# A change to a kernel

A Trainium2 kernel in raw Bass. Each change is traced through the code before it is run; then its result is given, and at the end why.

## The inputs

From the reference program:

~~~python
kernel_name = 'mk_perceiver_d2_seqx_r2_9d626f'
~~~

The reference program's inputs, by name, type and shape:

~~~text
x: float32 [8, 64, 512]
ctx_1024: float32 [8, 1601, 512]
mask_BxS2_bk0: bool [8, 1601]
L0_xattn_wq: float32 [512, 512]
L0_xattn_bq: float32 [512]
L0_xattn_wk: float32 [512, 512]
L0_xattn_bk: float32 [512]
L0_xattn_wv: float32 [512, 512]
L0_xattn_bv: float32 [512]
L0_xattn_wo: float32 [512, 512]
L0_xattn_bo: float32 [512]
L0_attn_Wq: float32 [16, 32, 32]
L0_attn_Wp: float32 [512, 512]
L0_attn_bp: float32 [512]
L0_ffn_gate_w: float32 [64, 512]
L0_ffn_gate_bias: float32 [64]
L0_ffn_Wg: float32 [64, 352, 512]
L0_ffn_Wu: float32 [64, 352, 512]
L0_ffn_Wd: float32 [64, 512, 352]
L0_ffn_Sg: float32 [704, 512]
L0_ffn_Su: float32 [704, 512]
L0_ffn_Sd: float32 [512, 704]
L1_xattn_Wq: float32 [512, 512]
L1_xattn_bq: float32 [512]
L1_xattn_Wkv: float32 [512, 1024]
L1_xattn_bkv: float32 [1024]
L1_xattn_Wo: float32 [512, 512]
L1_xattn_bo: float32 [512]
L1_attn_Wq: float32 [512, 512]
L1_attn_Wk: float32 [512, 512]
L1_attn_Wv: float32 [512, 512]
L1_attn_Wo: float32 [512, 512]
L1_attn_bo: float32 [512]
L1_ffn_rhs: float32 [512, 512]
~~~

## The kernel

This version passes the check below. Parts that the changes do not touch are left out, as marked.

~~~python
from contextlib import ExitStack
import numpy as np
import concourse.bass as bass
from concourse import mybir
F32 = mybir.dt.float32
F32R = mybir.dt.float32r
BF16 = mybir.dt.bfloat16
I32 = mybir.dt.int32
U32 = mybir.dt.uint32
U8 = mybir.dt.uint8
ALU = mybir.AluOpType
ACT = mybir.ActivationFunctionType
AX = mybir.AxisListType
RMAX = bass.bass_isa.ReduceOp.max
P = 128
B, S1, D, S2 = 8, 64, 512, 1601
T = B * S1
NT = T // P
NC = D // P
H, HD = 16, 32
NP = H // 2
E, I, TOPK, NG, TG = 64, 352, 8, 8, 4
NE = E + 2
MAXT = (T * TOPK + E * (P - 1)) // P
NBUF = 4
NCOL = -(-MAXT // NBUF) * NBUF
IJ = [(0, 128), (128, 128), (256, 96)]
KC = [(0, 384), (384, 384), (768, 384), (1152, 449)]
KW = [384, 384, 384, 512]
KN = [384, 384, 384, 450]
KT_N = 13
WGU3_AT = 11384
EPS = 1e-5
NEG = -1e30
ROUND = 12582912.0
# ... lines 36 to 42 stand in the diff
            return ctx.enter_context(nc.sbuf_tensor(name, shape, dt))
        def sem(name):
            return ctx.enter_context(nc.semaphore(name))
        x = sb("x", [P, NT, D])
        xnT = sb("xnT", [P, NC, T])
        zT = xnT[:, :, :].rearrange("p (jj h) t -> p jj h t", jj=2)
        qbd = sb("qbd", [P, NC, B, P])
        z = sb("z", [P, 2, NP, HD])
        ident = sb("ident", [P, P])
        causal = sb("causal", [P, S1])
        halfmask = sb("halfmask", [P, 2])
        bias_c = sb("bias_c", [P, 4, NC])
        bias_r = sb("bias_r", [P, D])
        vbias = sb("vbias", [P, D])
        gbias = sb("gbias", [P, E])
        wbd = sb("wbd", [P, NC, P])
        wsmall = sb("wsmall", [P, NC, HD])
        gatew = sb("gatew", [P, NC, E])
        st = sb("st", [P, NT, 6])
        mv = sb("mv", [P, NT, 2])
        rstd = sb("rstd", [P, NT])
        neg_half = sb("neg_half", [P, NT])
        smx = sb("smx", [P, 2, 16])
        ssum = sb("ssum", [P, 16])
# ... lines 67 to 69 left out
        R0 = sb("R0", [P, 13400])
        S_N = 14200 + NT * D + 4 * NC * D
        with nc.sbuf_tensor("S", [P, S_N], F32) as S:
# ... lines 73 to 75 left out
        slot_at = lambda i: 14200 + NT * D + i * NC * D
        square = lambda v, at, n: v[:, at:at + n * D].rearrange("p (t d) -> p t d", d=D)
# ... lines 78 to 80 left out
        class Arena:
            def __init__(self, region, at=0):
                self.region, self.at = region, at
            def view(self, *dims):
                n = int(np.prod(dims))
                v = self.region[:, self.at:self.at + n]
                self.at += n
                if len(dims) == 1:
                    return v
                names = "abcd"[:len(dims)]
                return v.rearrange(f"p ({' '.join(names)}) -> p {' '.join(names)}",
                                   **{k: d for k, d in zip(names, dims)})
        m = Arena(R1)
        kT = m.view(NC, T)
        v64 = m.view(NT, D)
        s64 = [m.view(NP, 2, S1) for _ in range(2)]
        pT64 = m.view(NP, P)
        ctx0 = m.view(NC, T)
        flat = lambda v: v.rearrange("p a b -> p (a b)")
        m = Arena(R0)
        wgu = [m.view(NC, 2, I) for _ in range(2)]
        wgu.append(Arena(qbd[:, :, :, :].rearrange("p a b c -> p (a b c)")).view(NC, 2, I))
        wgu.append(Arena(R1, WGU3_AT).view(NC, 2, I))
        wdn = [m.view(3, D) for _ in range(3)]
        idle = Arena(flat(xnT[:, :, :]))
        wdn.append(idle.view(3, D))
        xgT = [m.view(NC, P), idle.view(NC, P)]
        xg = [xn[:, k, :] for k in range(NBUF)]
        yrow = [x[:, k, :] for k in range(NBUF)]
# ... lines 110 to 115 left out
        assert m.at <= 13400, m.at
        m = Arena(R1)
# ... lines 118 to 120 left out
        zero512 = m.view(D)
# ... lines 122 to 139 left out
        wnorm = m.view(NT)
        wk = m.view(NT * 8)
        slk = m.view(NT * 8)
        sdiv = m.view(NT * 8)
        smod = m.view(NT * 8)
        tokv = m.view(NT * 8)
        cnt = m.view(E)
        ntile = m.view(E)
        cum = m.view(E)
        base = m.view(E)
        cmp64 = m.view(E)
        oneA = [m.view(8, P) for _ in range(2)]
        eqB = m.view(8, NCOL)
        twoB = [m.view(8, 2, NCOL) for _ in range(2)]
        assert m.at <= 14200, m.at
        iotap = sb("iotap", [P, 1])
        pad_row = sb("pad_row", [P, 1])
        tok_id = sb("tok_id", [P, NT])
        idx_tab = sb("idx_tab", [P, NCOL], I32)
        w_tab = sb("w_tab", [P, NCOL])
        gcol = sb("gcol", [P, NBUF], I32)
        scol = sb("scol", [P, NBUF], I32)
        eot = sb("eot", [P, 2])
        eot_row = sb("eot_row", [1, P], I32)
# ... lines 164 to 169 stand in the diff
            return [region[:, at + NC * k0:at + NC * (k0 + w)].rearrange("p (c k) -> p c k", c=NC)
                    for (k0, _), w in zip(KC, KW)]
        SP = KT_N * P
        ctx_raw, ctx_lo, ctx_hi = chunks(R1, 0), chunks(S_r, 0), chunks(S_r, NC * SP)
        assert WGU3_AT >= NC * (SP + KC[3][0]) and WGU3_AT + NC * 2 * I <= 14200
        qraw, qzero = (R1[:, 2 * NC * SP + i * P:2 * NC * SP + (i + 1) * P] for i in range(2))
        kh = [[sb(f"kh{i}{half}", [P, KN[3]], F32R) for half in "hl"] for i in range(2)]
        qb = [[sb(f"qb{i}{half}", [P, P], F32R) for half in "hl"] for i in range(2)]
        wkv_hi, wkv_lo = ([square(S_r, slot_at(i), NC) for i in ii] for ii in ((0, 2), (1, 3)))
        m = Arena(R0, 13400 - NC * D)
        wq1 = m.view(NC, D)
        pTx = [S[:, 14200 + i * 4 * P:14200 + (i + 1) * 4 * P].rearrange("p (a b) -> p a b", a=4) for i in range(2)]
        mx4 = sb("mx4", [P, 2, 4])
        nmx = sb("nmx", [P, 2])
        rsx = sb("rsx", [P, 2])
        rix = sb("rix", [P, 2])
        m = Arena(R0)
        rhs = m.view(NC, D)
        rabs = m.view(D)
        rscale = m.view(D)
        lscale = m.view(NT)
        linv = m.view(NT)
        rtmp = m.view(NC, D)
        rq = m.view(NC, D // 2).bitcast(BF16)
        lq = m.view(NC, T // 2).bitcast(BF16)
        ld_x = sem("ld_x"); ld_l0kv = sem("ld_l0kv"); ld_l0v = sem("ld_l0v"); ld_l0q = sem("ld_l0q"); ld_l0o = sem("ld_l0o")
        ld_bias = sem("ld_bias"); ld_small = sem("ld_small"); ld_p = sem("ld_p"); ld_boa = sem("ld_boa")
        ld_gate = sem("ld_gate"); ld_sh = sem("ld_sh"); ld_l1q = sem("ld_l1q"); ld_l1o = sem("ld_l1o")
        ld_l1a = sem("ld_l1a"); ld_l1ao = sem("ld_l1ao"); ld_bo1 = sem("ld_bo1"); ld_boa1 = sem("ld_boa1")
        ld_rhs = sem("ld_rhs"); ld_wkv = sem("ld_wkv"); ld_vb1 = sem("ld_vb1")
        consts = sem("consts"); pool_seq = sem("pool_seq"); dve_seq = sem("dve_seq")
        mv_ready = sem("mv_ready"); rstd_ready = sem("rstd_ready"); xn_ready = sem("xn_ready"); xt_made = sem("xt_made"); xT_ready = sem("xT_ready")
        xb_ready = sem("xb_ready"); q_made = sem("q_made"); q_ready = sem("q_ready")
        k_made = sem("k_made"); k_ready = sem("k_ready"); v_made = sem("v_made"); v_ready = sem("v_ready")
        sc_made = sem("sc_made"); sm_ready = sem("sm_ready"); p_ready = sem("p_ready")
        pt_made = sem("pt_made"); pt_act = sem("pt_act"); pt_dve = sem("pt_dve"); pv_made = sem("pv_made")
        z_ready = sem("z_ready"); zt_made = sem("zt_made"); zt_ready = sem("zt_ready")
        pj_made = sem("pj_made"); x_ready = sem("x_ready")
        wbd_ready = sem("wbd_ready"); zpad_set = sem("zpad_set"); rix_ready = sem("rix_ready"); dve_x = sem("dve_x")
        dve_seq3 = sem("dve_seq3"); dve_seq4 = sem("dve_seq4"); pool_seq4 = sem("pool_seq4")
        ff_x = sem("ff_x"); ff_y = sem("ff_y")
        lg_made = sem("lg_made"); lg_exp = sem("lg_exp"); sel_ready = sem("sel_ready"); rank_made = sem("rank_made")
        ab_ready = sem("ab_ready"); tab_made = sem("tab_made"); eot_ready = sem("eot_ready")
        eot_made = sem("eot_made"); tables = sem("tables"); rows_out = sem("rows_out"); acc_out = sem("acc_out")
        sh_g = sem("sh_g"); sh_u = sem("sh_u"); sh_silu = sem("sh_silu"); sh_h = sem("sh_h")
        sh_t = sem("sh_t"); sh_ht = sem("sh_ht"); sh_d = sem("sh_d"); sh_y = sem("sh_y")
# ... lines 216 to 222 stand in the diff
        w_hi = sem("w_hi"); w_lo = sem("w_lo"); hi_ready = sem("hi_ready"); lo_ready = sem("lo_ready"); lo0_ready = sem("lo0_ready")
        pads_set = sem("pads_set"); kx_made = sem("kx_made"); kh_ready = sem("kh_ready"); kl_ready = sem("kl_ready"); vx_made = sem("vx_made"); vx_ready = sem("vx_ready")
        q_taken = sem("q_taken"); qh_set = sem("qh_set"); ql_ready = sem("ql_ready"); sx_made = sem("sx_made"); sx_read = sem("sx_read"); sx_max = sem("sx_max")
        px_ready = sem("px_ready"); ptx_made = sem("ptx_made"); ptx_act = sem("ptx_act"); ptx_dve = sem("ptx_dve")
        pvx_part = sem("pvx_part"); zx_ready = sem("zx_ready")
        ztx_made = sem("ztx_made"); ztx_ready = sem("ztx_ready"); xx_ready = sem("xx_ready")
        rq_ready = sem("rq_ready"); lq_made = sem("lq_made"); lq_ready = sem("lq_ready")
        ff_made = sem("ff_made"); rabs_ready = sem("rabs_ready"); rmax_ready = sem("rmax_ready"); out_done = sem("out_done")
        pj1_made = sem("pj1_made")
        class Chain:
            def __init__(self, eng, s):
                self.eng, self.s, self.n = eng, s, 0
            def __call__(self, ins):
                ins.then_inc(self.s, 1)
                self.n += 1
                self.eng.wait_ge(self.s, self.n)
        def count(eng, value):
            return value if isinstance(value, int) else eng.snap(eng.to_reg(value))
        def ln_dve(dve, link, n):
            for t in range(NT):
                last = nc.vector.bn_stats(st[:, t, :], x[:, t, :])
            link(last)
            for t in range(NT):
                last = nc.vector.bn_aggr(mv[:, t, :], st[:, t, :])
            link(last)
            nc.vector.tensor_scalar(rstd[:, :], mv[:, :, 1], EPS, None, ALU.add).then_inc(mv_ready, 1)
# ... lines 249 to 273 left out
        def q_dve(dve, L, bias, bank=4):
            for dc in range(NC):
                dve.wait_ge(q_made, NC * L + dc + 1)
                src = PS[:, bank + dc, :].rearrange("p (b q) -> p b q", b=B)
                for h in range(2):
                    dst = qbd[:, dc, :, h * S1:(h + 1) * S1]
                    if bias is None:
                        last = nc.vector.tensor_scalar(dst, src, halfmask[:, h:h + 1], None, ALU.mult)
                    else:
                        last = nc.vector.tensor_scalar(dst, src, bias_c[:, bias, dc:dc + 1], halfmask[:, h:h + 1],
                                                       ALU.add, ALU.mult)
                last.then_inc(q_ready, 1)
        def att_pe(pe, L, wo):
# ... lines 287 to 301 left out
            for t in range(NT):
# ... lines 303 to 313 left out
                for m in range(NP):
                    for par in range(2):
                        v0 = (2 * (m % 4) + m // 4) * 64
                        last = nc.tensor.matmul(PS[:, 6 + par, m * 64:(m + 1) * 64],
                                                pT64[64 * par:64 * par + 64, m, :],
                                                v64[64 * par:64 * par + 64, t, v0:v0 + 64],
# ... lines 320 to 356 left out
        def att_dve(dve, link, L, masked, between=()):
            def pre(t):
# ... lines 359 to 361 left out
                if masked:
                    link(nc.vector.tensor_tensor(s, src, causal[:, :].unsqueeze(1).unsqueeze(1)
                                                 .to_broadcast([P, NP, 2, S1]), ALU.add))
# ... lines 365 to 370 left out
            for t in range(NT):
# ... lines 372 to 375 left out
                link(nc.vector.tensor_reduce(ssum[:, :].rearrange("p (a b) -> p a b", a=NP), s64[t % 2],
                                             AX.X, ALU.add))
# ... lines 378 to 393 left out
                nc.vector.tensor_tensor(x[:, t, :], x[:, t, :], PS[:, 5, :], ALU.add).then_inc(x_ready, 1)
            dve.wait_ge(x_ready, (L + 1) * NT)
        XB = [1, 2, 4]
        def add_out_bias(pool, n, after):
            pool.wait_ge(xn_ready, NT * after)
            nc.gpsimd.tensor_tensor(x[:, :, :], x[:, :, :],
                                    bias_r[:, :].unsqueeze(1).to_broadcast([P, NT, D]), ALU.add).then_inc(xb_ready, 1)
        with nc.Block() as block:
            @block.sync
            def _(sp):
# ... lines 404 to 408 left out
                sp.dma_start(vbias[:, :], a["l0_bv"].to_broadcast([P, D])).then_inc(ld_bias, 16)
                sp.dma_start(slot[0][:, :, :], a["l0_wq"]).then_inc(ld_l0q, 16)
                sp.dma_start(bias_r[:, :], a["l0_bo"].to_broadcast([P, D])).then_inc(ld_bias, 16)
                sp.dma_start(slot[3][:, :, :], a["l0_wo"]).then_inc(ld_l0o, 16)
                sp.dma_start(wsmall[:, :, :], a["l0a_wq"]).then_inc(ld_small, 16)
                sp.dma_start(gatew[:, :, :], a["gate_w"]).then_inc(ld_gate, 16)
                sp.dma_start(gbias[:, :], a["gate_b"].to_broadcast([P, E])).then_inc(ld_gate, 16)
                for k in range(2):
                    sp.dma_start(wgu[k], a["w_gu"][E + k]).then_inc(ld_sh, 16)
                    sp.dma_start(wdn[k][:, 0:2, :], a["w_dna"][E + k]).then_inc(ld_sh, 16)
                    sp.dma_start(wdn[k][0:96, 2, :], a["w_dnb"][E + k]).then_inc(ld_sh, 16)
                sp.wait_ge(k_made, NC)
                sp.dma_start(slot[1][:, :, :], a["l0a_wp"]).then_inc(ld_p, 16)
                sp.wait_ge(xb_ready, 1)
                sp.dma_start(bias_r[:, :], a["l0a_bp"].to_broadcast([P, D])).then_inc(ld_boa, 16)
                sp.wait_ge(v_ready, NT)
                sp.dma_start(vbias[:, :], a["l1_bv"].to_broadcast([P, D])).then_inc(ld_vb1, 16)
                sp.dma_start(mask8[:, :], a["mask"][0:1, :].to_broadcast([P, S2])).then_inc(mask_ld, 16)
                for i in range(2):
                    sp.wait_ge(pj_made, NT * (2 - i))
                    sp.dma_start(slot[1 + 2 * i][:, :, :], a["l1_wkv"][:, :, i * D:(i + 1) * D]).then_inc(ld_wkv, 16)
                sp.wait_ge(consts, 1)
                sp.wait_ge(xn_ready, 3 * NT)
# ... lines 432 to 440 stand in the diff
                link(nc.gpsimd.memset(neg_half[:, :], -0.5))
                link(nc.gpsimd.memset(ident[:, :], 0.0))
                link(nc.gpsimd.affine_select(out=ident[:, :], in_=ident[:, :], compare_op=ALU.not_equal, fill=1.0,
                                             base=0, pattern=[[-1, P]], channel_multiplier=1))
                link(nc.gpsimd.memset(causal[:, :], 0.0))
                for h in range(2):
                    r = slice(64 * h, 64 * h + 64)
                    link(nc.gpsimd.affine_select(out=causal[r, :], in_=causal[r, :], compare_op=ALU.is_ge, fill=NEG,
                                                 base=0, pattern=[[-1, S1]], channel_multiplier=1))
                for g in range(4):
                    r = slice(32 * g, 32 * g + 32)
                    link(nc.gpsimd.memset(halfmask[r, 0:1], 1.0 - g % 2))
                    link(nc.gpsimd.memset(halfmask[r, 1:2], float(g % 2)))
                link(nc.gpsimd.memset(wbd[:, :, :], 0.0))
                link(nc.gpsimd.iota(iotap[:, :], [[0, 1]], base=0, channel_multiplier=1,
                                    allow_small_or_imprecise_dtypes=True))
                link(nc.gpsimd.iota(pad_row[:, :], [[0, 1]], base=T, channel_multiplier=1,
                                    allow_small_or_imprecise_dtypes=True))
                link(nc.gpsimd.iota(tok_id[:, :], [[P, NT]], base=-T, channel_multiplier=1,
                                    allow_small_or_imprecise_dtypes=True))
                nc.gpsimd.memset(eot[:, :], 0.0).then_inc(consts, 1)
                ln_pool(pool, 0)
                pool.wait_ge(ld_small, 16)
# ... lines 464 to 480 left out
                nc.gpsimd.memset(zero512, 0.0).then_inc(zpad_set, 1)
            @block.tensor
            def _(pe):
# ... lines 484 to 537 left out
                def shared_out(k):
# ... lines 539 to 542 left out
                    for j, (i0, n) in enumerate(IJ):
# ... lines 544 to 548 left out
                    for j, (i0, n) in enumerate(IJ):
# ... lines 550 to 624 left out
            def _(dve):
# ... lines 626 to 629 left out
                for t in range(NT):
                    dve.wait_ge(v_made, t + 1)
                    nc.vector.tensor_tensor(v64[:, t, :], PS[:, 4 + t, :], vbias[:, :], ALU.add).then_inc(v_ready, 1)
# ... lines 633 to 655 left out
                def shared_add(t):
                    dve.wait_ge(sh_d, 2 * t + 2)
                    nc.vector.tensor_tensor(x[:, t, :], x[:, t, :], PS[:, 7, :], ALU.add).then_inc(sh_y, 1)
# ... lines 659 to 662 left out
                link(nc.vector.tensor_scalar(fl(scores), fl(scores), 1.0, None, ALU.add))
                link(nc.vector.reciprocal(fl(scores), fl(scores)))
                link(nc.vector.tensor_tensor(choice, scores, gbias[:, :].unsqueeze(1).to_broadcast([P, NT, E]), ALU.add))
# ... lines 666 to 669 left out
                link(nc.vector.tensor_tensor(gsum, srt[:, :, :, 0], srt[:, :, :, 1], ALU.add))
# ... lines 671 to 696 left out
                nc.vector.tensor_reduce(sel, eq.rearrange("p a k e -> p a e k"), AX.X, ALU.add).then_inc(sel_ready, 1)
# ... lines 698 to 702 left out
                link(nc.vector.tensor_reduce(wsum, tmp64, AX.X, ALU.add))
                link(nc.vector.tensor_scalar(wsum, wsum, 1e-20, None, ALU.add))
# ... lines 705 to 708 left out
                link(nc.vector.tensor_reduce(wk, eqtf, AX.X, ALU.add))
# ... lines 710 to 712 left out
                for j in range(1, T // P):
                    link(nc.vector.scalar_tensor_tensor(out=ntile, in0=cnt, scalar=float(j * P), in1=ntile,
                                                        op0=ALU.is_gt, op1=ALU.add))
                link(nc.vector.memset(base, 0.0))
                link(nc.vector.tensor_tensor_scan(cum, ntile, base, 0.0, ALU.add, ALU.add))
                link(nc.vector.tensor_tensor(base, cum, ntile, ALU.subtract))
                link(nc.vector.tensor_scalar(base, base, float(P), None, ALU.mult))
                link(nc.vector.tensor_tensor(slotm, PS[:, 0, 0:NT * E].rearrange("p (a b) -> p a b", a=NT),
                                             base.unsqueeze(1).to_broadcast([P, NT, E]), ALU.add))
                link(nc.vector.tensor_scalar(cmp64, cum, iotap[:, 0:1], None, ALU.is_le))
                link(nc.vector.tensor_reduce(eot[:, 0:1], cmp64, AX.X, ALU.add))
# ... lines 724 to 728 left out
                link(nc.vector.tensor_reduce(slk, eqtf, AX.X, ALU.add))
                link(nc.vector.tensor_scalar(sdiv, slk, 1.0 / P, -63.5 / P, ALU.mult, ALU.add))
                link(nc.vector.tensor_scalar(sdiv, sdiv, ROUND, None, ALU.add))
                link(nc.vector.tensor_scalar(sdiv, sdiv, -ROUND, None, ALU.add))
                link(nc.vector.scalar_tensor_tensor(out=smod, in0=sdiv, scalar=-float(P), in1=slk,
                                                    op0=ALU.mult, op1=ALU.add))
# ... lines 735 to 747 left out
                                            smod[:, k8].unsqueeze(2).to_broadcast([P, 8, P]), ALU.is_equal)
                    link(nc.vector.tensor_tensor(eqB, iota128[:, 0:NCOL].unsqueeze(1).to_broadcast([P, 8, NCOL]),
                                                 sdiv[:, k8].unsqueeze(2).to_broadcast([P, 8, NCOL]), ALU.is_equal))
                    nc.vector.tensor_tensor(twoB[t % 2][:, :, 0, :], eqB,
                                            tokv[:, k8].unsqueeze(2).to_broadcast([P, 8, NCOL]), ALU.mult)
                    nc.vector.tensor_tensor(twoB[t % 2][:, :, 1, :], eqB,
                                            wk[:, k8].unsqueeze(2).to_broadcast([P, 8, NCOL]),
                                            ALU.mult).then_inc(ab_ready, 1)
                dve.wait_ge(eot_made, 1)
                nc.vector.tensor_copy(eot_row[:, :], PS[0:1, 0, 0:P])
                link(nc.vector.tensor_scalar(wsum[:, 0:1], cum[:, E - 1:E], 1.0 / NBUF, 0.5 - 0.5 / NBUF,
                                             ALU.mult, ALU.add))
                link(nc.vector.tensor_scalar(wsum[:, 0:1], wsum[:, 0:1], ROUND, None, ALU.add))
                link(nc.vector.tensor_scalar(wsum[:, 0:1], wsum[:, 0:1], -ROUND - 2.0, None, ALU.add))
                nc.vector.tensor_copy(n_iter[:, :], wsum[0:1, 0:1])
                dve.wait_ge(tab_made, NT)
                nc.vector.tensor_scalar(idx_tab[:, :], PS[:, 1, 0:NCOL], pad_row[:, 0:1], None, ALU.add)
                nc.vector.tensor_copy(w_tab[:, :], PS[:, 1, NCOL:2 * NCOL]).then_inc(tables, 1)
                shared_add(3)
                dve.wait_ge(tables, 1)
                dve.wait_ge(sh_y, NT)
        def iterations(eng):
            return eng.value_load(n_iter[0:1, 0:1], min_val=T * TOPK // P // NBUF - 2, max_val=NCOL // NBUF - 2) + 2
        def tile_before(r, k):
# ... lines 772 to 784 stand in the diff
        SLOTS = [[[words(slot) for slot in step] for step in half] for half in SLOTS]
        PRE = [words(text) for text in PRE]
        PRE_MADE = [w for part in PRE for w in part if w[0] != "s"]
        MADE = [[w for step in half for slot in step for w in slot if w[0] != "s"] for half in SLOTS]
        AT = [sum(len(q) for q in MADE[:dc]) for dc in range(4)]
        GROUPS = [(dc, w) for dc in range(4) for w in MADE[dc]]
        assert len(GROUPS) % 2 == 0 and PRE_MADE[-2:] == MADE[3][-2:] and len(PRE_MADE) == len(MADE[3])
        KTS = [[kt for kt in range(KT_N) if kt // 4 == tg] for tg in range(4)]
        rows = lambda kt: min(P, S2 - kt * P)
        plan = lambda b, dc: PRE_MADE if isinstance(b, int) and b < 0 else MADE[dc]
        group_of = lambda b, dc, w: AT[dc] + plan(b, dc).index(w)
        bank_of = lambda b, dc, w: 6 + group_of(b, dc, w) % 2
        chunk_of = lambda w: w[1] if w[0] == "k" else min(w[1] // 3, 3)
        key_half = lambda b, dc: 4 * b + dc + 1
        value_unit = lambda b, dc: 2 * b + (2 if dc == 3 else 1)
        def xattn_sync(sp):
            def load_ctx(b, bv):
                for c, (k0, n) in enumerate(KC):
                    sp.wait_ge(kx_made, 4 * (4 * b - 1) + c + 1)
                    sp.dma_start(ctx_raw[c][:, :, 0:n],
                                 a["ctxT"][bv, :, :, k0:k0 + n].rearrange("e p c k -> (e p) c k")
                                 ).then_inc(ctx_ld[c], 16)
            sp.wait_ge(mask_set, 1)
            sp.dma_start(mask8[:, :], a["mask"][1:2, :].to_broadcast([P, S2])).then_inc(mask_ld, 16)
            load_ctx(1, slice(1, 2))
            with sp.Fori(2, B) as b:
                sp.wait_ge(ld_l1q, 16)
                sp.wait_ge(mask_set, b)
                sp.dma_start(mask8[:, :], a["mask"][bass.ds(b, 1), :].to_broadcast([P, S2])).then_inc(mask_ld, 16)
                load_ctx(b, bass.ds(b, 1))
# ... lines 815 to 822 left out
            sp.dma_start(bias_r[:, :], a["l1a_bo"].to_broadcast([P, D])).then_inc(ld_boa1, 16)
# ... lines 824 to 830 left out
        def xattn_pool(pool):
# ... lines 832 to 836 left out
            def take_q(b, dc, bv):
                hi, lo = qb[dc % 2]
                nc.gpsimd.tensor_copy(qraw[:, :].unsqueeze(1) if not isinstance(bv, int) else qraw[:, :],
                                      qbd[:, dc, bv, :]).then_inc(q_taken, 1)
                pool.wait_ge(q_taken, 4 * b + dc + 1)
                nc.gpsimd.tensor_tensor(hi[:, :], qraw[:, :], qzero[:, :], ALU.add).then_inc(qh_set, 1)
# ... lines 843 to 855 left out
            with pool.Fori(1, B) as b:
                pool.wait_ge(q_ready, 3 * NC)
                pool.wait_ge(sx_made, 32 * b - 8)
                take_q(b, 0, bass.ds(b, 1))
                for c in range(4):
                    ctx_rest(b, c)
                for dc in (1, 2, 3):
                    pool.wait_ge(sx_made, 32 * b + 8 * (dc - 1))
                    take_q(b, dc, bass.ds(b, 1))
        def xattn_pe(pe):
            def group(b, dc, w):
                kind, i = w
                at, bank, made = group_of(b, dc, w), bank_of(b, dc, w), plan(b, dc)
# ... lines 869 to 876 left out
                if not (made is PRE_MADE and made.index(w) < 2):
                    dc2, (kind2, i2) = (dc, made[made.index(w) - 2]) if made is PRE_MADE else GROUPS[at - 2]
                    b2 = b if at >= 2 else b - 1
# ... lines 880 to 883 left out
                if kind == "k":
# ... lines 885 to 893 left out
                else:
                    f0, k0 = (0 if dc == 3 else 256), i * P - KC[need][0]
                    for cc in range(NC):
                        for w3, x3 in ((wkv_hi, ctx_hi), (wkv_hi, ctx_lo), (wkv_lo, ctx_hi)):
                            last = nc.tensor.matmul(PS[:, bank, 0:256], x3[need][:, cc, k0:k0 + P],
# ... lines 899 to 902 left out
            def score(b, dc, c):
# ... lines 904 to 907 left out
                if not (isinstance(b, int) and b < 0 and c == 0):
                    pe.wait_ge(sx_read, 8 * h + 2 * c)
                (qh, ql), (kh_, kl_) = qb[(dc + 1) % 2], kh[c % 2]
                for q3, k3 in ((qh, kh_), (qh, kl_), (ql, kh_)):
                    for p in range(2):
                        r = 64 * p
                        last = nc.tensor.matmul(PS[:, p, 0:n], q3[r:r + 64, :], k3[r:r + 64, 0:n],
                                                start=(q3 is qh and k3 is kh_), stop=(q3 is ql))
# ... lines 916 to 922 left out
            def turn_p(b, dc, p, tg):
                if tg == 0:
                    pe.wait_ge(px_ready, 2 * (4 * b + dc) + p + 1)
                for i, kt in enumerate(KTS[tg]):
# ... lines 927 to 930 left out
            def pv(b, dc, p, tg):
# ... lines 932 to 937 left out
                for i, kt in enumerate(KTS[tg]):
# ... lines 939 to 1006 left out
        def xattn_act(act):
# ... lines 1008 to 1021 left out
            def half(b, dc, bv, more=True):
                h = 4 * b + dc
                fetch = dc == 2 and not isinstance(b, int)
# ... lines 1025 to 1059 left out
            with act.Fori(0, B - 1) as b:
                for dc in range(4):
                    half(b, dc, bass.ds(S1 * b, S1))
            for dc in range(3):
                half(B - 1, dc, slice(T - S1, T))
            half(B - 1, 3, slice(T - S1, T), more=False)
        def xattn_dve(dve):
            link = Chain(dve, dve_seq3)
            seq = dve_x
            def v_out(b, dc, i):
                n, hf = rows(i), 0 if dc == 3 else 1
                dve.wait_ge(vx_made, KT_N * value_unit(b, dc) + i + 1)
                nc.vector.tensor_tensor(vx[hf][0:n, i, :], PS[0:n, bank_of(b, dc, ("v", i)), 0:256],
                                        vbias[0:n, hf * 256:hf * 256 + 256], ALU.add).then_inc(vx_ready, 1)
            def key_low(b, dc, c):
# ... lines 1075 to 1077 left out
                nc.vector.scalar_tensor_tensor(out=lo[:, 0:n], in0=PS[:, bank_of(b, dc, ("k", c)), 0:n],
                                               scalar=bias_c[:, 3, f:f + 1], in1=hi[:, 0:n].bitcast(F32),
                                               op0=ALU.add, op1=ALU.subtract).then_inc(kl_ready, 1)
            def masked(b, dc, c):
                h, (k0, n) = key_half(b, dc), KC[c]
                for p in range(2):
# ... lines 1084 to 1086 left out
                    nc.vector.tensor_tensor_reduce(out=sx[2 * ((dc + 1) % 2) + p][:, k0:k0 + n], in0=PS[:, p, 0:n],
                                                   in1=maskadd[:, k0:k0 + n], scale=1.0, scalar=-3e38, op0=ALU.add,
# ... lines 1089 to 1102 left out
            def project_out(t):
                dve.wait_ge(xb_ready, 3)
                dve.wait_ge(pj1_made, t + 1)
                nc.vector.tensor_tensor(x[:, t, :], x[:, t, :], PS[:, 6 + t % 2, :], ALU.add).then_inc(xx_ready, 1)
# ... lines 1107 to 1121 left out
                        nc.vector.tensor_copy(pTx[1][0:n, :, :].rearrange("p a b -> p (a b)")[:, 0:w],
                                              PS[0:n, 3, 0:w]).then_inc(ptx_dve, 1)
                        for w in share[1 + tg // 2]:
                            token(b, dc, w)
                        if not more and tg == 1:
                            project_out(p)
                        if not more and tg == 3 and p == 1:
                            project_out(2)
                    dve.wait_ge(rix_ready, n2 + 1)
                    dve.wait_ge(pvx_part, 4 * n2 + 4)
                    for q in range(2):
                        r = slice(64 * q, 64 * q + 64)
                        ins = nc.vector.tensor_scalar(z[r, hf, j, :], PS[r, 4, q * HD:(q + 1) * HD],
                                                      rix[r, p:p + 1], None, ALU.mult)
                    ins.then_inc(zx_ready, 1)
                    for w in share[3]:
                        token(b, dc, w)
            nc.vector.memset(rix[:, :], 0.0).then_inc(zx_ready, 1)
            for c in (2, 3):
                n = KC[c][1]
                dve.wait_ge(hi_ready, c + 1)
                nc.vector.tensor_tensor(ctx_lo[c][:, :, 0:n], ctx_raw[c][:, :, 0:n],
                                        ctx_hi[c][:, :, 0:n].bitcast(F32), ALU.subtract).then_inc(lo0_ready, 1)
            set_mask(1)
# ... lines 1146 to 1152 stand in the diff
            for w in PRE[1]:
                token(-1, 3, w)
            with dve.Fori(0, B - 1) as b:
                for dc in range(4):
                    half(b, dc)
            for dc in range(3):
                half(B - 1, dc)
            half(B - 1, 3, more=False)
            project_out(NT - 1)
            dve.wait_ge(xx_ready, NT)
        with nc.Block() as block:
            @block.sync
            def _(sp):
                def load(r, k):
                    i = NBUF * r + k
                    e = sp.value_load(eot_row[0:1, column(r, k)], min_val=0, max_val=E - 1)
                    ev = bass.ds(e, 1)
                    if not isinstance(r, int):
                        sp.wait_ge(u_made, i - NBUF + 1)
                    sp.dma_start(wgu[k].rearrange("p c g i -> p (c g i)"),
                                 a["w_gu2"][ev, :, :].rearrange("e p n -> (e p) n")).then_inc(w_gu[k], 16)
                    if not isinstance(r, int):
                        sp.wait_ge(y_made, i - NBUF + 1)
                    sp.dma_start(wdn[k][:, 0:2, :].rearrange("p c n -> p (c n)"),
                                 a["w_dna2"][ev, :, :].rearrange("e p n -> (e p) n")).then_inc(w_dn[k], 16)
                    sp.dma_start(wdn[k][0:96, 2, :],
                                 a["w_dnb"][ev, :, :].rearrange("e p n -> (e p) n")).then_inc(w_dn[k], 16)
                n = iterations(sp)
# ... lines 1181 to 1187 stand in the diff
                for c, (k0, w) in enumerate(KC):
                    sp.dma_start(ctx_raw[c][:, :, 0:w], a["ctxT"][0, :, :, k0:k0 + w]).then_inc(ctx_ld[c], 16)
# ... lines 1190 to 1197 stand in the diff
                def gather(r, k):
                    i = NBUF * r + k
                    pool.wait_ge(tables, 1)
                    if not (isinstance(r, int) and r == 0):
                        pool.wait_ge(xg_made, i - NBUF + 1)
                    nc.gpsimd.tensor_copy(gcol[:, k:k + 1], idx_tab[:, column(r, k)]).then_inc(gcol_set, 1)
                    col_set = count(pool, i + 1)
                    pool.wait_ge(tables, 1)
                    pool.wait_ge(gcol_set, col_set)
                    pool.indirect_dma_start(out=xg[k], out_offset=None, in_=xrow,
                                            in_offset=bass.IndirectOffsetOnAxis(ap=gcol[:, k:k + 1], axis=0)
# ... lines 1209 to 1224 stand in the diff
                for i in range(2):
                    rest(wkv_lo[i], slot[1 + 2 * i], wkv_hi[i], w_lo, w_hi, i + 1)
                for k in range(NBUF):
                    gather(1, k)
                    scatter(0, k)
                with pool.Fori(2, n) as r:
                    for k in range(NBUF):
                        gather(r, k)
                        scatter(r - 1, k)
                for k in range(NBUF):
                    scatter(n - 1, k)
                    if k in (1, 2):
                        ctx_rest(0, k - 1)
                pool.wait_ge(hi_ready, 4)
                xattn_pool(pool)
            @block.tensor
            def _(pe):
                def after_first(r, k):
                    return not (isinstance(r, int) and r == 0 and k == 0)
                def rows_t(r, k):
                    pe.wait_ge(xg_loaded[k], 16 * (r + 1))
                    if after_first(r, k):
                        pe.wait_ge(xg_ready, NBUF * r + k)
# ... lines 1248 to 1250 left out
                def gate_up(r, k, gu):
                    i = NBUF * r + k
                    if gu == 0:
                        pe.wait_ge(xg_ready, i + 1)
# ... lines 1255 to 1261 left out
                def hidden_t(r, k):
# ... lines 1263 to 1266 left out
                    for j, (i0, w) in enumerate(IJ):
                        last = nc.tensor.transpose(PS[0:w, 2, j * P:(j + 1) * P], hid[:, i0:i0 + w], ident[:, :])
                    last.then_inc(ht_made, 1)
                def down(r, k):
# ... lines 1271 to 1273 left out
                    if after_first(r, k):
                        pe.wait_ge(y_ready, i)
                    for j, (i0, w) in enumerate(IJ):
                        last = nc.tensor.matmul(PS[:, 3, :], hT[0:w, j, :], wdn[k][0:w, j, :],
                                                start=(j == 0), stop=(j == 2))
                    last.then_inc(y_made, 1)
# ... lines 1280 to 1289 left out
                n = iterations(pe)
                pe.wait_ge(tables, 1)
                rows_t(0, 0)
                for k in range(NBUF):
                    step(0, k)
                with pe.Fori(1, n - 1) as r:
                    for k in range(NBUF):
                        step(r, k)
                for k in range(NBUF):
                    step(n - 1, k, more=k < NBUF - 1)
                hidden_t(n - 1, NBUF - 1)
                down(n - 1, NBUF - 1)
                xattn_pe(pe)
            @block.scalar
            def _(act):
                def rows_copy(r, k):
                    act.wait_ge(xg_made, NBUF * r + k + 1)
                    nc.scalar.copy(xgT[k % 2].rearrange("p a b -> p (a b)"), PS[:, 4, :]).then_inc(xg_ready, 1)
                def silu(r, k):
                    i = NBUF * r + k
                    act.wait_ge(g_made, i + 1)
                    if not (isinstance(i, int) and i == 0):
                        act.wait_ge(h_ready, i)
                    nc.scalar.activation(act_g, PS[:, 0, 0:I], ACT.Silu).then_inc(silu_ready, 1)
# ... lines 1314 to 1323 stand in the diff
                    if more:
                        rows_copy(*tile_after(r, k))
                    if not (isinstance(r, int) and r == 0 and k == 0):
                        rows_out_copy(*tile_before(r, k))
                n = iterations(act)
                act.wait_ge(ld_wkv, 32)
                for i in range(2):
                    nc.scalar.copy(wkv_hi[i], slot[1 + 2 * i][:, :, :]).then_inc(w_hi, 1)
                act.wait_ge(tables, 1)
                rows_copy(0, 0)
                for r in range(2):
                    for k in range(NBUF):
                        step(r, k)
                with act.Fori(2, n - 1) as r:
                    for k in range(NBUF):
                        step(r, k)
                for k in range(NBUF):
                    step(n - 1, k, more=k < NBUF - 1)
                    if k in (1, 2):
                        ctx_high(0, k - 1)
                rows_out_copy(n - 1, NBUF - 1)
                act.wait_ge(u_made, NBUF * n)
                xattn_act(act)
            @block.vector
            def _(dve):
                def mul(r, k):
# ... lines 1350 to 1352 left out
                    if not (isinstance(i, int) and i == 0):
                        dve.wait_ge(ht_made, i)
                    nc.vector.tensor_tensor(hid, act_g, PS[:, 1, 0:I], ALU.mult).then_inc(h_ready, 1)
                def hidden_copy(r, k):
                    i = NBUF * r + k
                    dve.wait_ge(ht_made, i + 1)
                    if not (isinstance(i, int) and i == 0):
                        dve.wait_ge(y_made, i)
# ... lines 1361 to 1374 left out
        with nc.Block() as block:
# ... lines 1376 to 1438 left out
            def _(dve):
# ... lines 1440 to 1450 left out
                def rhs_rounded():
                    link(nc.vector.tensor_tensor(rtmp, rhs, rabs.unsqueeze(1).to_broadcast([P, NC, D]), ALU.mult))
                    link(nc.vector.tensor_scalar(rtmp, rtmp, ROUND, None, ALU.add))
                def rhs_integers():
                    nc.vector.tensor_scalar(rq, rtmp, -ROUND, None, ALU.add).then_inc(rq_ready, 1)
# ... lines 1456 to 1461 left out
                for t in range(NT):
                    last = nc.vector.tensor_scalar(xn[:, t, :], xn[:, t, :], linv[:, t:t + 1], ROUND,
                                                   ALU.mult, ALU.add)
                link(last)
                for t in range(NT):
                    nc.vector.tensor_scalar(xn[:, t, :], xn[:, t, :], -ROUND, None, ALU.add).then_inc(lq_made, 1)
                for t in range(NT):
# ... lines 1469 to 1472 left out
                    nc.vector.tensor_tensor(x[:, t, :], x[:, t, :], rtmp[:, t, :], ALU.add).then_inc(ff_x, 1)
# ... lines 1474 to 1479 left out
def kernel(**inputs):
# ... lines 1481 to 1484 left out
    col = lambda b: b.reshape(NC, P).T
    row = lambda b: b.reshape(1, -1)
    ctxT = g["ctx_1024"].transpose(0, 2, 1)
    gate = _np.concatenate([g["L0_ffn_Wg"], g["L0_ffn_Sg"].reshape(2, I, D)])
    up = _np.concatenate([g["L0_ffn_Wu"], g["L0_ffn_Su"].reshape(2, I, D)])
    down = _np.concatenate([g["L0_ffn_Wd"], g["L0_ffn_Sd"].reshape(D, 2, I).transpose(1, 0, 2)]).transpose(0, 2, 1)
    gu = _np.stack([gate, up], axis=1).reshape(NE, 2, I, NC, P).transpose(0, 4, 3, 1, 2)
    laid = {
        "x": g["x"].reshape(NT, P, D).transpose(1, 0, 2),
        "ctx0": ctxT[:, :, :S1].reshape(B, NC, P, S1).transpose(2, 1, 0, 3).reshape(P, NC, T),
# ... lines 1495 to 1499 left out
        "bias_c": _np.stack([col(g["L0_xattn_bq"]), col(g["L0_xattn_bk"]), col(g["L1_xattn_bq"]),
                             col(g["L1_xattn_bkv"][:D])], axis=1),
        "l0a_wq": g["L0_attn_Wq"].reshape(NC, 4, HD, HD).transpose(1, 3, 0, 2).reshape(P, NC, HD),
        "l0a_wp": _heads64(g["L0_attn_Wp"].T), "l0a_bp": row(g["L0_attn_bp"]),
        "gate_w": _lin(g["L0_ffn_gate_w"].T), "gate_b": row(g["L0_ffn_gate_bias"]),
        "w_gu2": gu.reshape(NE, P, NC * 2 * I),
        "w_dna2": down[:, :2 * P].reshape(NE, 2, P, D).transpose(0, 2, 1, 3).reshape(NE, P, 2 * D),
        "w_dnb": down[:, 2 * P:],
        "l1_wq": _lin(g["L1_xattn_Wq"]), "l1_wkv": _lin(g["L1_xattn_Wkv"]), "l1_bv": row(g["L1_xattn_bkv"][D:]),
        "l1_wo": _heads(g["L1_xattn_Wo"]), "l1_bo": row(g["L1_xattn_bo"]),
        "l1a_wq": _lin(g["L1_attn_Wq"].T), "l1a_wk": _lin(g["L1_attn_Wk"].T), "l1a_wv": _lin(g["L1_attn_Wv"].T),
        "l1a_wo": _heads64(g["L1_attn_Wo"].T), "l1a_bo": row(g["L1_attn_bo"]),
# ... lines 1512 to 1515 left out
    for name, v in laid.items():
        v = _np.ascontiguousarray(v)
        arrays[f"in_{name}"] = v
        args[name] = nc.dram_tensor(f"in_{name}", v.shape, mybir.dt.from_np(v.dtype), kind="ExternalInput").ap()
    args["w_gu"] = args["w_gu2"].rearrange("e p (c g i) -> e p c g i", c=NC, g=2)
    args["w_dna"] = args["w_dna2"].rearrange("e p (c n) -> e p c n", c=2)
    y = nc.dram_tensor("out_0", (T, D), F32, kind="ExternalOutput").ap()
    perceiver(nc, args, y)
    r = _run(nc, [arrays], core_ids=[0])
    return r.results[0]["out_0"].reshape(B, S1, D)
~~~

## The check

Each version is built for the chip and then run in the instruction-level simulator with its race detector on. The run must end, and the outputs must be finite and agree with the reference within bounds. A version can fail by a data race, a semaphore race, a deadlock, NaN or inf, wrong values, a read of memory that it has not written, or a refusal by the build. The simulator fills memory that was never written with NaN and refuses most reads of bytes that still belong to an earlier tile.

## Change 1, to the kernel above

~~~diff
--- before.py
+++ after.py
@@ -36,7 +36,7 @@
 SC = float(HD) ** -0.5
 ROUTED_SCALE = 2.5
 def perceiver(nc, a, out):
-    acc = nc.dram_tensor("moe_acc", (T + P, D), F32, kind="Internal").ap()
+    acc = [nc.dram_tensor(f"moe_acc{i}", (T + P, D), F32, kind="Internal").ap() for i in range(2)]
     xrow = nc.dram_tensor("moe_rows", (T + P, D), F32, kind="Internal").ap()
     with ExitStack() as ctx:
         def sb(name, shape, dt=F32):
@@ -164,6 +164,7 @@
         n_iter = sb("n_iter", [1, 1], I32)
         m = Arena(R0)
         vx = [m.view(KT_N, D // 2) for _ in range(2)]
+        x_odd = Arena(R0, m.at).view(NT, D)
         sx = [m.view(S2) for _ in range(4)]
         assert m.at <= 13400, m.at
         def chunks(region, at):
@@ -216,7 +217,7 @@
         w_gu = [sem(f"w_gu{k}") for k in range(NBUF)]; w_dn = [sem(f"w_dn{k}") for k in range(NBUF)]; g_made = sem("g_made"); u_made = sem("u_made")
         silu_ready = sem("silu_ready"); h_ready = sem("h_ready"); ht_made = sem("ht_made")
         ht_ready = sem("ht_ready"); xg_loaded = [sem(f"xg_loaded{k}") for k in range(NBUF)]; xg_made = sem("xg_made")
-        xg_ready = sem("xg_ready"); y_made = sem("y_made"); y_ready = sem("y_ready"); y_added = sem("y_added")
+        xg_ready = sem("xg_ready"); y_made = sem("y_made"); y_ready = sem("y_ready"); y_added = [sem(f"y_added{i}") for i in range(2)]
         gcol_set = sem("gcol_set"); scol_set = sem("scol_set"); acc_in = sem("acc_in")
         ctx_ld = [sem(f"ctx_ld{c}") for c in range(4)]
         mask_ld = sem("mask_ld"); mask_set = sem("mask_set")
@@ -432,9 +433,11 @@
                 sp.wait_ge(zpad_set, 1)
                 sp.dma_start(xrow[0:T, :].rearrange("(t p) d -> p t d", p=P), xn[:, :, :]).then_inc(rows_out, 16)
                 sp.dma_start(xrow[T:T + P, :], zero512).then_inc(rows_out, 16)
-                sp.dma_start(acc[T:T + P, :], zero512).then_inc(acc_out, 16)
+                sp.dma_start(acc[0][T:T + P, :], zero512).then_inc(acc_out, 16)
+                for t in range(NT + 1):
+                    sp.dma_start(acc[1][t * P:(t + 1) * P, :], zero512).then_inc(acc_out, 16)
                 sp.wait_ge(rows_out, 32)
-                sp.wait_ge(acc_out, 16)
+                sp.wait_ge(acc_out, 16 * (NT + 2))
             @block.gpsimd
             def _(pool):
                 link = Chain(pool, pool_seq)
@@ -772,13 +775,15 @@
             return (r, k - 1) if k else (r - 1, NBUF - 1)
         def tile_after(r, k):
             return (r, k + 1) if k < NBUF - 1 else (r + 1, 0)
+        def scatters_before(r, k):
+            return NBUF // 2 * r + k // 2
         def column(r, k):
             return slice(NBUF * r + k, NBUF * r + k + 1) if isinstance(r, int) else bass.ds(NBUF * r + k, 1)
         SLOTS = [
             (("k0 v0", "v1 s0 k1", "v2", "s1 k2"), ("v3", "v4 s2 k3", "v5", "s3 v6")),
             (("k0 v7", "v8 s0 k1", "v9", "s1 k2"), ("v10", "v11 s2 k3", "", "s3 v12")),
             (("k0 k1", "s0 k2", "s1 k3", ""), ("", "s2", "", "s3")),
-            (("k0 v0 v1", "v2 s0 v3", "k1 v4", "s1 v5 v6"), ("k2 v7", "v8 s2 v9", "k3 v10", "v11 s3 v12")),
+            (("v0 v1 k0", "v2 s0 v3", "k1 v4", "s1 v5 v6"), ("k2 v7", "v8 s2 v9", "k3 v10", "v11 s3 v12")),
         ]
         PRE = ["k0 v0 v1 v2 k1 v3 v4 v5 v6 v7 v8", "s0 k2 v9 s1 k3 v10 s2 v11 s3 v12"]
         words = lambda text: [(w[0], int(w[1:])) for w in text.split()]
@@ -1146,7 +1151,10 @@
             dve.wait_ge(ld_vb1, 16)
             for w in PRE[0]:
                 token(-1, 3, w)
-            dve.wait_ge(acc_in, 16)
+            dve.wait_ge(acc_in, 32)
+            for t in range(NT):
+                last = nc.vector.tensor_tensor(x[:, t, :], x[:, t, :], x_odd[:, t, :], ALU.add)
+            link(last)
             ln_dve(dve, link, 3)
             xt_copy(dve, nc.vector.tensor_copy, 3, (1, 3))
             q_dve(dve, 2, 2, bank=0)
@@ -1181,7 +1189,7 @@
                 for k in range(NBUF):
                     load(0, k)
                     if k == 0:
-                        sp.dma_start(acc[0:T, :].rearrange("(t p) d -> p t d", p=P), x[:, :, :]).then_inc(acc_out, 16)
+                        sp.dma_start(acc[0][0:T, :].rearrange("(t p) d -> p t d", p=P), x[:, :, :]).then_inc(acc_out, 16)
                 with sp.Fori(1, n) as r:
                     for k in range(NBUF):
                         load(r, k)
@@ -1190,8 +1198,10 @@
                 sp.wait_ge(y_made, NBUF * n)
                 sp.dma_start(wq1, a["l1_wq"]).then_inc(ld_l1q, 16)
                 sp.dma_start(bias_r[:, :], a["l1_bo"].to_broadcast([P, D])).then_inc(ld_bo1, 16)
-                sp.wait_ge(y_added, 16 * NBUF * n)
-                sp.dma_start(x[:, :, :], acc[0:T, :].rearrange("(t p) d -> p t d", p=P)).then_inc(acc_in, 16)
+                for i in range(2):
+                    sp.wait_ge(y_added[i], 16 * (NBUF // 2) * n)
+                for i, dst in enumerate((x[:, :, :], x_odd)):
+                    sp.dma_start(dst, acc[i][0:T, :].rearrange("(t p) d -> p t d", p=P)).then_inc(acc_in, 16)
                 xattn_sync(sp)
             @block.gpsimd
             def _(pool):
@@ -1209,16 +1219,17 @@
                                             ).then_inc(xg_loaded[k], 16)
                 def scatter(r, k):
                     i = NBUF * r + k
-                    pool.wait_ge(acc_out, 32)
+                    pool.wait_ge(acc_out, 16 * (NT + 3))
                     pool.wait_ge(y_ready, i + 1)
-                    if not (isinstance(i, int) and i == 0):
-                        pool.wait_ge(y_added, 16 * i)
+                    if not (isinstance(r, int) and r == 0 and k < 2):
+                        pool.wait_ge(y_added[k % 2], 16 * scatters_before(r, k))
                     nc.gpsimd.tensor_copy(scol[:, k:k + 1], idx_tab[:, column(r, k)]).then_inc(scol_set, 1)
                     col_set = count(pool, i + 1)
                     pool.wait_ge(tables, 1)
                     pool.wait_ge(scol_set, col_set)
-                    pool.indirect_dma_start(out=acc, out_offset=bass.IndirectOffsetOnAxis(ap=scol[:, k:k + 1], axis=0),
-                                            in_=yrow[k], in_offset=None, compute_op=ALU.add).then_inc(y_added, 16)
+                    pool.indirect_dma_start(out=acc[k % 2],
+                                            out_offset=bass.IndirectOffsetOnAxis(ap=scol[:, k:k + 1], axis=0),
+                                            in_=yrow[k], in_offset=None, compute_op=ALU.add).then_inc(y_added[k % 2], 16)
                 n = iterations(pool)
                 for k in range(NBUF):
                     gather(0, k)
@@ -1314,10 +1325,10 @@
                 def rows_out_copy(r, k):
                     i = NBUF * r + k
                     if isinstance(i, int) and i == 0:
-                        act.wait_ge(acc_out, 32)
+                        act.wait_ge(acc_out, 16 * (NT + 3))
                     act.wait_ge(y_made, i + 1)
                     if not (isinstance(r, int) and r == 0):
-                        act.wait_ge(y_added, 16 * (i - NBUF + 1))
+                        act.wait_ge(y_added[k % 2], 16 * (scatters_before(r - 1, k) + 1))
                     nc.scalar.activation(yrow[k], PS[:, 3, :], ACT.Copy, scale=w_tab[:, column(r, k)]).then_inc(y_ready, 1)
                 def step(r, k, more=True):
                     silu(r, k)
~~~

### Trace

1. Hunks in order, with NT = 4, NBUF = 4.
 - `acc` becomes two DRAM tensors of T+P = 640 rows.
 - `x_odd` is a new view of R0 at `m.at` after `vx`.
 - `y_added` becomes two semaphores.
 - The first sync block zeroes all of `acc[1]`, and its waits on `acc_out` grow.
 - `scatters_before` is added, and in `SLOTS[3]` "k0 v0 v1" becomes "v0 v1 k0".
 - The DVE waits `acc_in` 32 and adds `x_odd` into `x`.
 - The x store goes to `acc[0]`. The final sync waits on both semaphores and makes two loads.
 - `scatter` and `rows_out_copy` use parity `k % 2`.

2. Are the `acc_out` totals right? The first block issues one pad store to `acc[0]` and NT+1 = 5 stores to `acc[1]`: 6 × 16 = 96. `sp.wait_ge(acc_out, 16 * (NT + 2))` asks for 96, all of them. The second block's store of x to `acc[0]` brings 112. `16 * (NT + 3)` is 112, awaited by `scatter` and by `rows_out_copy` at i = 0. Every wait is for the complete sum at that point, so partial counts from several DMAs cannot satisfy one early. Rows t·128 to t·128+127 for t = 0..4 cover 0..639 exactly, and `zero512` is [128, 512], so the shapes match. Its source is written before `zpad_set`, which sync awaits.

3. Are all bytes of both accumulators defined before an accumulate reads them? `acc[0]` rows 0..511 come from x and 512..639 from zeros; `acc[1]` is all zeros. The scatter's 112 covers these. Pad indices start at T and differ by partition, so they stay below 640.

4. Scatter order by hand. `scatters_before(r, k)` is 2r + k//2.
 - First trip: k = 0 and k = 1 skip the wait. (0,2) waits `y_added[0]` ≥ 16, which is scatter (0,0); (0,3) waits `y_added[1]` ≥ 16, which is (0,1).
 - r = 1: k = 0 waits 32, both even scatters of r = 0.
 - r = 5, k = 3: 2·5+1 = 11, so 176; the earlier odd scatters number 10 + 1 = 11.
 - Last trip: r = n−1, k = 2 waits 16(2n−1), and its own completion makes 32n.

 The Trainium skill's DMA page says that an accumulate beside another access of the same bytes must wait for the earlier semaphore. Per buffer each scatter waits for all its predecessors; across parities the DRAM tensors are different.

5. Could `scol[:, k:k+1]` be overwritten while an odd or even scatter still reads it? Column k was last used by scatter (r−1, k), of the same parity, with ordinal 2(r−1)+k//2+1. The wait before the copy is for 2r+k//2 scatters, which includes it. The other parity uses other columns, so they do not meet.

6. Could ACT overwrite `yrow[k]` early? `rows_out_copy` waits `16 * (scatters_before(r - 1, k) + 1)`. For (1,0): 16·(0+1) on `y_added[0]`, scatter (0,0). For (1,3): 16·(1+1) = 32 on `y_added[1]`, scatters (0,1) and (0,3). At loop r = 2, k = 0 the call is for (r−1, 3) as a register expression: again 32. At the end, (n−1,3): 16·(2(n−2)+2), ordinal of (n−2,3). The count names the last reader each time. This also waits for no more scatters than before: the pool reaches scatter (r−1,k) after gather (r,k), whose condition is unchanged, so no new cycle arises.

7. Final loads. Sync waits `16 * (NBUF // 2) * n` = 32n on each semaphore: n·2 scatters each, complete. So x, still the source of scatters until then, is free, and both DRAM tensors are final. The two loads give `acc_in` 32, and the DVE now waits for 32.

8. Is R0 free for `x_odd`? `vx` takes 2·13·256 = 6656 words, so `x_odd` is 6656..8703. From the earlier R0 layout: `wgu` 0..5631, `wdn[0]` 5632..7167, `wdn[1]` 7168..8703. The overlap is with `wdn[0]` and `wdn[1]`, exactly ending with the latter. Their last reader is the PE in `down`, and `sp.wait_ge(y_made, NBUF * n)` precedes the load on the same queue. The loads that wrote those weights were awaited by those matmuls in the unprinted part of `down`. `wq1` sits at 11352..13399 and does not meet it.

9. Does anything of the next phase write those bytes before the addition has read them? `sx[0]` is 6656..8256 and `sx[1]` begins at 8257, so both overlap. Their first writer is `masked` on the DVE; for b = −1, dc = 3 its index is 2·((3+1)%2)+p, that is `sx[0]` and `sx[1]`, a direct hit in bytes. It comes from "s" words. `PRE[0]` is "k0 v0 … v8" with none; `PRE[1]` holds s0 onward, and it runs after `link(last)`, `ln_dve` and `q_dve`. `PRE[0]`'s `v_out` writes `vx[0]`, below 3328. The addition therefore finishes before the first `sx` write, on the same engine with a semaphore wait between.

10. The addition itself: two fp32 SBUF inputs from partition 0, [128, 512], legal for the DVE. The four are issued in order and `link(last)` holds before `bn_stats` reads x; the DVE is strict FIFO. `link` gains one increment and one matching wait. The pool's later bias addition is gated by `xn_ready`, after normalization, so it sees the summed x. The value is x + even scatters + odd scatters, the same sum as before up to fp32 rounding.

11. The `SLOTS` reordering. Group counts: MADE[0] 11, MADE[1] 10, MADE[2] 4, MADE[3] 17; AT = 0, 11, 21, 25; total 42, even. Both MADE[3] and PRE_MADE end "v11 v12" and have 17 members, so the asserts hold. New placement: v0 is group 25 bank 7, v1 26 bank 6, k0 27 bank 7, v2 28 bank 6. The k order and v order are separately unchanged, so `kx_made` and `vx_made` ordinals keep their meaning. Each bank's previous tenant comes from `GROUPS[at - 2]`: v0 after k2 of dc 2, v1 after k3, k0 after v0, v2 after v1.

12. Can the new order block? PE issues v0, v1, k0; k0 needs v0 drained by the DVE. The DVE's tokens run v0, v1, then k0's low part, after ACT's high part. ACT waits for k0 from the PE and is not needed for v0 or v1. s0 stands one step later, after k0. A possible trap is a context wait attached only to k words, but v3 already precedes k1 and v6 precedes k2 in this plan, and `need` appears in the v branch. v0 and k0 share chunk 0. The wait lines themselves are left out. Writing `vx[0]` in dc 3 meets no reader: its columns 0..255 serve the earlier halves, and dc 3 reads `vx[1]`.

13. Weighing. Scatter counts, zeroing and reuse of `yrow` and `scol` all close. The riskiest new access is the `x_odd` load over `wdn` and under `sx`; `sp.wait_ge(y_made, NBUF * n)` closes the earlier side and `link(last)` ahead of `PRE[1]` the later one. Residual doubt lies in unprinted waits for the reordered slot or for `acc_in`. The forecast is that the version passes.

Verdict before the run: it passes the check (chance of passing: 87 in 100).

### Result

The version passed the check. It also gave the right result on a Trainium2 chip.

## Why change 1 passed

A near version failed with a data race:

~~~text
RaceCondition: Single-core race (core 0)
WRITE(x) without proper synchronization with prior op WRITE(x) which is Activation instruction #271, but this WRITE is only synchronized with Activation instructions through #270. The current op is SDMA packets on HWDGE queue of SP (qSPDynamicHW) engines 0,1,2,3,4,5,6,7,8,9,10,11,12,13,14,15 (#231 on engine 0).
Prior Instruction I-5285 : ACT Activation out=[dt.float32@x_set+1536:[[2048, 128], [1, 512]]] in=[dt.float32@PS_set+1536:[[4096, 128], [1, 512]], 0, dt.float32@w_tab_set:R[Activation_tmp_5283][[96, 128], [1, 1]], 0] func=ActivationFunctionType.Copy  update:S[y_ready]++1
[cut]
~~~

From that version to this one:

~~~diff
--- before.py
+++ after.py
@@ -1199,6 +1199,7 @@
                 sp.dma_start(wq1, a["l1_wq"]).then_inc(ld_l1q, 16)
                 sp.dma_start(bias_r[:, :], a["l1_bo"].to_broadcast([P, D])).then_inc(ld_bo1, 16)
+                for i in range(2):
+                    sp.wait_ge(y_added[i], 16 * (NBUF // 2) * n)
                 for i, dst in enumerate((x[:, :, :], x_odd)):
-                    sp.wait_ge(y_added[i], 16 * (NBUF // 2) * n)
                     sp.dma_start(dst, acc[i][0:T, :].rearrange("(t p) d -> p t d", p=P)).then_inc(acc_in, 16)
                 xattn_sync(sp)
~~~

The delicate spot is the reload of x after the expert loop. x is also the staging buffer: `yrow = [x[:, k, :] for k in range(NBUF)]`. ACT fills all four rows and the scatters read them, rows 0 and 2 for `acc[0]`, rows 1 and 3 for `acc[1]`. The load from `acc[0]` overwrites the whole of x, so it must follow the scatters of both parities, although its source concerns only the even ones.

This version runs `sp.wait_ge(y_added[i], 16 * (NBUF // 2) * n)` for both i before either load. Each count is the full 2n scatters. A scatter waits `y_ready` for its own ACT copy, so both waits together order every copy and scatter read before the load.

The near version waited inside the load loop, so the load into x followed `y_added[0]` alone. The message fits: the earlier writer is an Activation into `x_set+1536`, which is 3·512 and so `yrow[3]`, an odd tile. The SP load was ordered only through #270, not #271. That #271 is the copy for (n−1, 3) is likely; the message gives the row of x but not the trip.

The rule comes from the code and the message: a load needs the finish of every user of its destination. The Trainium skill adds that only a completion semaphore orders DMAs.

The trace in hindsight. Step 7 decided it: it put both waits ahead of both loads and said x was "still the source of scatters until then". Step 13 ranked the `x_odd` load as riskiest, while the near run failed at the load into x, which step 7 had already closed.

Recounted: `acc_out` 96 then 112; 2n scatters per parity; `x_odd` at 6656..8703; 42 groups; v0, v1, k0, v2 in banks 7, 6, 7, 6. All agree. 

Steps 8 and 12 leaned on left-out waits in `down`, the key and value groups, and on an unprinted claim that dc 3 reads `vx[1]`. The pass settles, for the simulator, the doubts about the reordered slot and `acc_in`; the chip result was also right.

To carry over. When one accumulator is split into two with separate semaphores, check each load against every user of its destination buffer, not only against the semaphore of the accumulator it reads.
